# A change to a kernel

A Trainium2 kernel in raw Bass. Each change is traced through the code before it is run; then its result is given, and at the end why.

## The inputs

The reference program's inputs, by name, type and shape:

~~~text
L0_attn_x: float32 [2, 1024, 512]
L0_attn_Wq: float32 [512, 512]
L0_attn_bq: float32 [512]
L0_attn_Wk: float32 [128, 512]
L0_attn_bk: float32 [128]
L0_attn_Wv: float32 [128, 512]
L0_attn_bv: float32 [128]
L0_attn_Wo: float32 [512, 512]
L0_attn_bo: float32 [512]
L0_ffn_gate_w: float32 [1408, 512]
L0_ffn_up_w: float32 [1408, 512]
L0_ffn_down_w: float32 [512, 1408]
L0_ffn_gate_s: float32 [1408]
L0_ffn_up_s: float32 [1408]
L0_ffn_down_s: float32 [512]
~~~

## The kernel

This version passes the check below. Parts that the changes do not touch are left out, as marked.

~~~python
import itertools
from contextlib import ExitStack
import numpy as np
import concourse.bass as bass
import concourse.mybir as mybir
F32 = mybir.dt.float32
F32R = mybir.dt.float32r
BF16 = mybir.dt.bfloat16
ALU = mybir.AluOpType
ACT = mybir.ActivationFunctionType
AX = mybir.AxisListType
B, T, D = 2, 1024, 512
NKV, HD, F = 8, 16, 1408
KT = D // 128
FI = F // 128
NG = B * NKV
LEAD = 4
NP_ = 9
QPART = (0, 1, 0)
KPART = (0, 0, 1)
KEPT = 6
NC_ = 16 * len(KPART)
class Count:
    def __init__(self, sem):
        self.sem, self.v, self.after = sem, 0, {}
    def next(self, key=None, n=1):
        self.v += n
        self.after[key] = self.v
        return self.sem, n
    def at(self, key=None):
        return self.sem, self.after.get(key, 1)
class Once:
    def __init__(self, e):
        self.e, self.passed = e, {}
    def wait_ge(self, sem, value):
        if value > self.passed.get(sem, 0):
            self.passed[sem] = value
            self.e.wait_ge(sem, value)
class Blank:
    def __getattr__(self, name):
        return lambda *a, **k: self
    def __enter__(self):
        return self
    def __exit__(self, *a):
        return False
    def __lt__(self, other):
        return True
def post_ln_layer(nc, xT_d, x_d, wqk_d, wv_d, bqk_d, bv_d, wo_d, bo_d, wf_d, gs_d, us_d, ds_d,
                  cos_d, sin_d, id_d, sel_d, out_d):
    mscr = nc.dram_tensor("mscr", [2, 2, 4, 512], F32, kind="Internal").ap()
    pscr = nc.dram_tensor("pscr", [2 * 5, 2, 128, 1024], F32, kind="Internal").ap()
    vscr = nc.dram_tensor("vscr", [8, 256, 1024], F32, kind="Internal").ap()
    tscr = nc.dram_tensor("tscr", [3, 512, 512], F32, kind="Internal").ap()
    rscr = nc.dram_tensor("rscr", [8, 8, 1024], F32, kind="Internal").ap()
    with ExitStack() as ctx:
        def sb(name, shape, dt=F32):
            return ctx.enter_context(nc.sbuf_tensor(name, shape, dt))
# ... lines 58 to 71 left out
        ve = sb("ve", [128, 2, 4])
        nmx = sb("nmx", [128, 2, 32])
        msp = sb("msp", [128, 32], F32R)
        mrow = sb("mrow", [128, 2, 32])
# ... lines 76 to 81 left out
        A = sb("A", [128, 17152])
# ... lines 83 to 92 left out
        NB_ = 9216 + 512 * (NP_ - 1) + 2208 + 1024 + 6144 + 1024
# ... lines 94 to 96 left out
        def at(name, off, shape, dt=F32):
            return nc.alloc_sbuf_tensor_at(name, shape, dt, offset=base + off)
        sel = at("sel", base_a - base + 4 * 14720, [128, 6, 128], F32R)
        hi_r = [at(f"hi_r{i}", base_a - base + 4 * (11264 + 1024 * i), [128, 1024], F32R) for i in range(2)]
        lo_r = [at(f"lo_r{i}", base_a - base + 4 * (9216 + 1024 * i), [128, 1024], F32R) for i in range(2)]
        in_a = lambda c: base_a - base + 4 * c
        xl = at("xl", in_a(3072), [128, 2, KT, 512], F32R)
        xh = [at(f"xh{j}", in_a(13824 + 512 * j) if j < 6 else 86656 + 2048 * (j - 6), [128, 512], F32R)
              for j in range(8)]
        wl = [at(f"wl{m}", in_a(512 * m), [128, KT, 128], F32R) for m in range(5)]
        wh = [at(f"wh{m}", p, [128, KT, 128], F32R)
              for m, p in enumerate((84608, in_a(2048), in_a(0), in_a(512), 82560))]
        xh0 = [at(f"xh0{j}", 66176 + 2048 * j, [128, 512], F32R) for j in range(8)]
        xl0 = [at(f"xl0{j}", base_x - base + 2048 * j, [128, 512], F32R) for j in range(8)]
        wh0 = {m: at(f"wh0{m}", 82560 + 4096 * (m - 1), [128, KT, 128], F32R) for m in (1, 2, 3)}
        wl0 = {m: at(f"wl0{m}", 84608 + 4096 * (m - 1), [128, KT, 128], F32R) for m in (1, 2, 3)}
        ath = [at(f"ath{k}", in_a(3072 + 1024 * k), [128, 1024], F32R) for k in range(KT)]
        atl = [at(f"atl{k}", 66176 + 4096 * k, [128, 1024], F32R) for k in range(KT)]
        woh = at("woh", in_a(13824), [128, KT, 512], F32R)
        wol = at("wol", base_wo - base, [128, KT, 512], F32R)
        o = 0
        Qt, Kt = [], []
        for i in range(3):
            Qt.append(at(f"Qt{i}", 4 * o, [128, 2, 1024], F32R))
            Kt.append(at(f"Kt{i}", 4 * o + 8192, [128, 1024], F32R))
            o += 3072
        Pb = [Bn[:, o + 512 * i:o + 512 * i + 512] for i in range(NP_ - 1)] + [P8[:, :]]
        o += 512 * (NP_ - 1)
        Vflat = Bn[:, o:o + 2208]
        Vp = Bn[:, o:o + 2176].rearrange("p (b t v c) -> p b t v c", b=B, t=8, v=NKV)
        vo = o
        o += 2208
        pvs = [Bn[:, o + 512 * i:o + 512 * i + 512] for i in range(2)]
        o += 1024
        AT = [Bn[:, o + 1024 * i:o + 1024 * i + 1024] for i in range(6)]
        o += 6144
        RB = Bn[:, o:o + 1024]
        o += 1024
        assert o == NB_
        PSA = ctx.enter_context(nc.psum_tensor("PSA", [128, 4, 512], F32))
        PS2 = ctx.enter_context(nc.psum_tensor("PS2", [128, 3, 512], F32))
        PV = ctx.enter_context(nc.psum_tensor("PV", [128, 512], F32))
        sg = [at("sg0", 8192, [128, 512])[:, :], at("sg1", 28672, [128, 512])[:, :]]
        hTx = [[at(f"hT{p}{i}", 2048 * (2 * i + j), [128, 512], F32R) for j, p in enumerate("hl")] for i in range(2)]
        x1Tx = [[at(f"x1T{p}{n}", o + 8192 * j, [128, KT, 512], F32R) for j, p in enumerate("hl")]
                for n, o in enumerate((12288, 32 * ((base_a + 8223) // 32) - base))]
        hTz = [[at(f"hz{p}{i}", (12288 + 4096 * i if i < 4 else in_a(12800 + 1024 * (i - 4))) + 2048 * j, [128, 512], F32R)
                for j, p in enumerate("hl")] for i in range(KEPT)]
        wplace = ([32768, 34816, 10240] + [53248, 55296, 30720] + [74368, 76416, 78464] + [80512, 94848]
                  + [36864 + 2048 * j for j in range(8)] + [57344 + 2048 * j for j in range(4)]
                  + [in_a(7680 + 512 * j) for j in range(10)])
        wr = [[at(f"wr{i}_{j}", wplace[3 * i + j], [128, 512], F32R) for j in range(3)] for i in range(FI)]
        ath1 = [at(f"ath1{k}", in_a(12800 + 1024 * k), [128, 1024], F32R) for k in range(KT)]
        atl1 = [at(f"atl1{k}", 66176 + 4096 * ((4 + k) % 6), [128, 1024], F32R) for k in range(KT)]
        woh1 = [at(f"woh1{k}", p, [128, 512], F32R)
                for k, p in enumerate((in_a(6160), in_a(6672), 90752, 92800))]
        yt = [at(f"yt{j}", 12288 + 4096 * j, [128, 1024])[:, :] for j in range(2)]
        x1Tf = [at("x1Tf0", 10240, [128, KT, 512]), at("x1Tf1", 36864, [128, KT, 512])]
        hTf = [at(f"hTf{i}", 30720 + 2048 * i, [128, 512])[:, :] for i in range(3)]
        zzf = at("zzf", 30720 + 14336, [128, 4, 512])
        lowsum, lowf = at("lowsum", 80512, [128, 512])[:, :], at("lowf", 78464, [128, 512])[:, :]
        x1 = [x1a[:, :, :], x1b[:, :, :]]
        def zz(x, t):
            return A[:, 512 * t:512 * t + 512] if x else zzf[:, t, :]
        def pair_of(tile, j):
            return tile[:, 2 * j:2 * j + 2, :].rearrange("p j c -> p (j c)")
        def bank(i):
            return PS2[:, i, :] if i < 3 else PV[:, :]
        def cols_of(i, h):
            return [t[:, 512 * h:512 * h + 512] for t in (qraw[i], qrots[i], cosT, sinT)]
        def h_parts(q):
            return hTx[q % 2] if q < 4 * FI - KEPT else hTz[q - 4 * FI + KEPT]
        counts = []
        def count(name):
            counts.append(Count(ctx.enter_context(nc.semaphore(name))))
            return counts[-1]
        def counts_of(name, keys):
            return {k: count(f"{name}{k}") for k in keys}
        landed = counts_of("l_", (
            [f"xT{h}{k}" for h in range(2) for k in range(KT)] + [f"wq{m}" for m in range(5)]
            + ["bqk", "sel", "sin0", "cos0", "sin1", "cos1", "wv", "bv", "id", "wo", "bo", "ds", "gs", "us"]
            + [f"x{b}{part}" for b in range(B) for part in range(4)] + ["xTb0", "xTb1"]
            + [f"wf{i}" for i in range(FI)] + ["wo2", "wo3"]))
        parts_out = counts_of("parts_out", range(2))
        swapped_in = counts_of("swapped_in", range(2))
        rows_in = counts_of("rows_in", range(3))
        max_in = counts_of("max_in", range(3))
        max_out = counts_of("max_out", range(2))
        num_out = counts_of("num_out", range(2))
        num_in = counts_of("num_in", range(2))
        den_in, rec_out, rec_in = count("den_in"), count("rec_out"), count("rec_in")
        x1_out = counts_of("x1_out", range(1, 4))
        x1_in = counts_of("x1_in", range(1, 4))
        out_out = counts_of("out_out", range(2))
        wr_in = {(i, p): count(f"wr_in{i}_{p}") for i in range(FI) for p in range(2)}
        pe_first, pe_pick = count("pe_first"), count("pe_pick")
        pe_proj, pe_val, pe_max = count("pe_proj"), count("pe_val"), count("pe_max")
        pe_score, pe_pv, pe_out = count("pe_score"), count("pe_pv"), count("pe_out")
        pe_flag, pe_turn, pe_gate, pe_down = count("pe_flag"), count("pe_turn"), count("pe_gate"), count("pe_down")
        act_ev, act_hi, act_pick = count("act_ev"), count("act_hi"), count("act_pick")
        act_split, act_exp, act_pv = count("act_split"), count("act_exp"), count("act_pv")
        act_silu, act_h, act_x, act_parts = count("act_silu"), count("act_h"), count("act_x"), count("act_parts")
        dve_const, dve_rope, dve_lo, dve_pick = count("dve_const"), count("dve_rope"), count("dve_lo"), count("dve_pick")
        dve_val, dve_ms, dve_rec = count("dve_val"), count("dve_ms"), count("dve_rec")
        dve_max = counts_of("dve_max", range(3))
        dve_y, dve_st, dve_x1, dve_flag = count("dve_y"), count("dve_st"), count("dve_x1"), count("dve_flag")
        dve_gate, dve_h, dve_x, dve_z = count("dve_gate"), count("dve_h"), count("dve_x"), count("dve_z")
        dve_out, dve_turn, dve_parts = count("dve_out"), count("dve_turn"), count("dve_parts")
        pool_ms = count("pool_ms")
        pool_one, pool_cs, pool_rope = count("pool_one"), count("pool_cs"), count("pool_rope")
        pool_split, pool_xb, pool_at = count("pool_split"), count("pool_xb"), count("pool_at")
        pool_low, pool_ve, pool_add = count("pool_low"), count("pool_ve"), count("pool_add")
        U = 16 * NG
        SPLIT = U - 12
        HELD = 4 * FI - KEPT
        stream = [(n, qt, g) for n in range(NG) for qh in range(2) for qt in range(4 * qh, 4 * qh + 4)
                  for g in (2, 0, 3, 1)]
        jobs = [(0, 1), (0, 2), (0, 3), (1, 4), (1, 0), (1, 1), (1, 2), (1, 3)]
        project_at = {(1, 10): 2, (4, 10): 3, (5, 2): 4, (6, 2): 5, (8, 2): 6, (8, 10): 7}
        rope_end = {(0, 2): (0, "h0"), (0, 4): (0, "h1"), (0, 5): (0, "out"),
                    (0, 6): (1, "rope"), (0, 10): (1, "h0"), (0, 12): (1, "h1"), (0, 13): (1, "out")}
        for at_u, j in project_at.items():
            u0 = 16 * at_u[0] + at_u[1] + 8
            rope_end.update({divmod(u0, 16): (j, "h0"), divmod(u0 + 2, 16): (j, "h1"), divmod(u0 + 3, 16): (j, "out")})
        values_at = (2, 10)
        out_at = {(10, 2): 0, (10, 10): 1, (11, 2): 2, (11, 10): 3}
        norm_at = {(10, 10): 0, (11, 2): 1, (11, 10): 2}
        recip_at = {(2, 13): 0, (4, 13): 1, (6, 5): 2, (8, 5): 3, (10, 5): 4, (12, 5): 5, (14, 5): 6}
        divide_at = {divmod(16 * n + v + 6, 16): kc for (n, v), kc in recip_at.items()}
        gather_at = {(n, {0: 13}.get(n, 5)): n + 2 for n in range(NG - 2)}
        x_at = {(part // 2, 8 * (part % 2)): (0, part) for part in range(4)}
        x_at.update({(2 + part // 2, 5 + 8 * (part % 2)): (1, part) for part in range(4)})
        ffn_at, low_at = {}, {}
        for i in range(FI):
            ffn_at.setdefault(divmod((181, 184, 189, 192, 204, 205, 207, 209, 221, 223, 228)[i], 16), []).append(i)
            low_at.setdefault(divmod(180 + 8 * (1, 1, 2, 3, 4, 4, 5, 5, 6, 6, 7)[i], 16), []).append(i)
        before_flag = 508
        crosswise = (0, 2, 1, 3)
        def p_index(c):
            return c % NP_ if c < 4 * SPLIT else (c + 4) % (NP_ - 1)
        p_user, p_before = {}, {}
        for c in range(4 * U):
            p_before[c] = p_user.get(p_index(c))
            p_user[p_index(c)] = c
        def slot_of(k):
            return k % 3 if k <= 20 else (k + (k >= before_flag)) % 2
        def by_halves(k):
            return k >= 24
        def last_steps(hh):
            return sorted({slot_of(k): k for k in range(16 * hh, 16 * hh + 16)}.values())
        def joined(hh):
            return hh >= 1
        def apart(hh):
            return 1 <= hh < 2 * NG - 1
        def low_max(hh):
            return (pool_ms if apart(hh) else dve_ms).at(("low", hh))
        def whole(hh):
            if joined(hh):
                return [dve_ms.at(("join", hh))]
            return [dve_max[slot_of(k)].at(k) for k in last_steps(hh)]
        def slot_pair(s):
            return PSA[:, 2 * s:2 * s + 2, :] if s < 2 else PS2[:, 0:2, :]
        score_bank = {}
        for c in range(4 * SPLIT):
            score_bank[c] = len(score_bank) % 3
        oldest = len(score_bank)
        last_ring = [oldest % 3, (oldest + 1) % 3, (oldest + 2) % 3, 4, 5]
        for i, (u, g) in enumerate(itertools.product(range(SPLIT, U), crosswise)):
            score_bank[4 * u + g] = last_ring[i % 5]
        def score_tile(i):
            return PS2[:, i, :] if i < 3 else PSA[:, i - 4, :]
        def free_banks(u):
            last = score_bank[4 * u + 1]
            return (last + 1) % 3, last
        def ffn_slots(x):
            if x:
                order = [("turn", 0), ("turn", 1), 0, 1, *range(3, FI + 6), ("out", 0), ("out", 1), FI + 6,
                         ("out", 2), ("out", 3), *range(FI + 7, 4 * FI)]
            else:
                order = [("turn", 0), ("turn", 1)]
                for q in range(4 * FI):
                    tb, i = divmod(q, FI)
                    order += [q, *([("out", 2 * q - 6), ("out", 2 * q - 5)] if q in (3, 4) else ())]
                    order += [("turn", 2 * tb + 2 + (i == 6))] if i in (4, 6) and tb < 3 else []
            slots = {what: (513 + j) % 2 for j, what in enumerate(order)}
            if x:
                slots["turn", 1] = slots["turn", 0]
            return slots
        def stays(x):
            return HELD if x else 4 * FI - 2
        def gate_pairs(x, tb, i, j, k):
            if x:
                return [(wr[i][j][:, 128 * k:128 * k + 128], t[:, k, :]) for t in x1Tx[tb % 2]]
            return [(wf[:, i, j, 128 * k:128 * k + 128], x1Tf[tb % 2][:, k, :])]
        def gate_bank(x, q, j):
            if x and q == 2:
                return PS2[:, score_bank[4 * U - 3 + j], :]
            return PSA[:, 2 * ffn_slots(x)[q] + j, :]
        def fill_series():
            return {u: 2 for u in range(U - 8, U)}
        def steps_done(u):
            return min(2 * LEAD + 16 + 2 * (u + 1), len(stream))
        def tensor(e):
            w = Once(e)
            bank_free, slot_free = [None] * 6, [None] * 3
            first_half_free = [None] * 3
            def clear(point):
                if point:
                    w.wait_ge(*point)
            def product(ps, b, m, h, k, first, last, done=None):
                if b == 0 and m in (0, 4):
                    w.wait_ge(*landed[f"wq{m}"].at())
                    w.wait_ge(*landed[f"xT{h}{k}"].at())
                    pairs = [(wqk[:, m, k, :], xT[:, h, k, :])]
                elif b == 0:
                    w.wait_ge(*pool_split.at(("x0", h, k)))
                    w.wait_ge(*pool_split.at(("w0", m)))
                    pairs = [(v[m][:, k, :], t[4 * h + k][:, :]) for v, t in ((wh0, xh0), (wl0, xh0), (wh0, xl0))]
                else:
                    w.wait_ge(*pool_split.at(("x", h)))
                    w.wait_ge(*pool_split.at(("w", m)))
                    hi, lo = xh[4 * h + k][:, :], xl[:, h, k, :]
                    pairs = [(wh[m][:, k, :], hi), (wl[m][:, k, :], hi), (wh[m][:, k, :], lo)]
                for i, (v, t) in enumerate(pairs):
                    end = i == len(pairs) - 1
                    op = e.matmul(ps, v, t, start=first and i == 0, stop=last and end)
                    if end and done:
                        op.then_inc(*done)
            def fill(i, h, *ks):
                for k in ks:
                    done = pe_first.next((i, h)) if k == KT - 1 else None
                    product(PSA[:, 2 * i + h, :], 0, (4, 0)[i], h, k, k == 0, k == KT - 1, done)
            def pick(i, h, m0, ps, point):
                w.wait_ge(*point)
                w.wait_ge(*act_pick.at("sel"))
                c = slice(512 * h, 512 * h + 512)
                e.matmul(ps, sel[:, m0, :], hi_r[i][:, c], start=True, stop=False)
                e.matmul(ps, sel[:, m0 + 1, :], lo_r[i][:, c], start=False, stop=True).then_inc(
                    *pe_pick.next((i, h, m0)))
            def project_half(j, h, i, ks):
                b, m = jobs[j]
                clear(bank_free[i])
                for k in ks:
                    done = pe_proj.next((b, m, h)) if k == KT - 1 else None
                    product(bank(i), b, m, h, k, k == 0, k == KT - 1, done)
                if ks[-1] == KT - 1:
                    bank_free[i] = act_ev.at((b, m, h))
            def value_rows(b, t, i, ks=range(KT)):
                h = t // 4
                w.wait_ge(*landed["wv"].at())
                if b == 0:
                    for k in range(KT):
                        w.wait_ge(*landed[f"xT{h}{k}"].at())
                else:
                    w.wait_ge(*landed[f"xTb{h}"].at())
                clear(bank_free[i])
                c = slice(128 * (t % 4), 128 * (t % 4) + 128)
                for k in ks:
                    op = e.matmul(bank(i)[:, c], xT[:, h, k, c], wv[:, k, :], start=(k == 0), stop=(k == KT - 1))
                if t % 4 == 3 and k == KT - 1:
                    op.then_inc(*pe_val.next((b, h)))
                    bank_free[i] = dve_val.at((b, h))
            def maxima_half(j):
                if j >= 2 * len(stream):
                    return
                k, h = divmod(j, 2)
                n, qt, g = stream[k]
                s = slot_of(k)
                clear(first_half_free[s] if h == 0 and first_half_free[s] else slot_free[s])
                if h == 0:
                    if n == 0:
                        for point in first_rows[qt // 4]:
                            w.wait_ge(*point)
                    else:
                        w.wait_ge(*rows_in[n % 3].at(n))
                p = 64 * (g // 2)
                op = e.matmul(slot_pair(s)[:, h, :], Qt[n % 3][p:p + NC_, g % 2, 128 * qt:128 * qt + 128],
                              Kt[n % 3][p:p + NC_, 512 * h:512 * h + 512], start=True, stop=True)
                if h == 0 and by_halves(k):
                    op.then_inc(*pe_max.next((k, 0)))
                if h == 1:
                    op.then_inc(*pe_max.next(k))
                    slot_free[s] = dve_max[s].at(k)
                    first_half_free[s] = dve_max[s].at((k, 0)) if by_halves(k) else None
            def scores(u, g):
                n, v = divmod(u, 16)
                qh, kt = divmod(v, 8)
                c = 4 * u + g
                i = score_bank[c]
                clear(bank_free[i])
                w.wait_ge(*max_in[n % 3].at(2 * n + qh))
                if n == 0:
                    for point in first_rows[qh]:
# ... lines 390 to 440 left out
            def flag_sum():
                s = before_flag % 2
                clear(slot_free[s])
                w.wait_ge(*dve_flag.at("max"))
                w.wait_ge(*dve_const.at())
                e.matmul(slot_pair(s)[0:1, 0, 0:1], lowb[:, :], ones[:, :], start=True, stop=True).then_inc(*pe_flag.next())
                slot_free[s], first_half_free[s] = dve_flag.at("flag"), None
# ... lines 448 to 508 left out
            def feed_forward(x):
                series = fill_series() if x else {}
                done = 0
                bank_free[4], bank_free[5] = first_half_free[0] or slot_free[0], slot_free[0]
                for u in range(SPLIT, U):
                    for g in crosswise:
                        scores(u, g)
                    if x and u in (SPLIT, SPLIT + 2):
                        turn_rows(x, 0, (u - SPLIT) // 2)
                    for _ in range(series.get(u, 0)):
                        gate_products(x, 0, done, done + 1)
# ... lines 520 to 533 left out
                for q in range(2 if x else 0, 4 * FI):
                    tb, i = divmod(q, FI)
                    if not x or q >= 4:
                        gate_products(x, q, 0, 16 if x else 8)
                    first_out = FI + 5 if x else 3
# ... lines 539 to 573 left out
            def advance(times):
                for _ in range(times):
                    maxima_half(next(halves))
            def pick_last(a):
                clear(bank_free[3])
                pick(1, 1, 2 + 2 * a, bank(3), pool_cs.at("lo"))
                bank_free[3] = act_pick.at(("q", 1, a))
# ... lines 581 to 600 left out
            def background(u):
# ... lines 602 to 608 left out
                if at_u in out_at:
                    t2 = out_at[at_u]
                    out_project(False, 0, t2, [bank(i) for i in pair], [bank_free[i] for i in pair])
                    for j, i in enumerate(pair):
                        bank_free[i] = dve_y.at((False, 0, 2 * t2 + j))
            for u in range(SPLIT):
                at_u = divmod(u, 16)
                for g in range(4):
# ... lines 617 to 640 left out
        def scalar(e):
            w = Once(e)
            def load(dst, src, name):
                e.dma_start(dst, src).then_inc(*landed[name].next(n=16))
            def evacuate_last():
                raw, qrot, _, _ = cols_of(1, 1)
                w.wait_ge(*pe_first.at((1, 1)))
                w.wait_ge(*landed["bqk"].at())
                e.activation(raw, PSA[:, 3, :], ACT.Identity, bias=bqk[:, 0:1]).then_inc(*act_ev.next(("first", 1, 1)))
            def swap_last():
                raw, qrot, _, _ = cols_of(1, 1)
                w.wait_ge(*act_ev.at(("first", 1, 1)))
                for p in (0, 64):
                    e.copy(qrot[64 - p:128 - p, :], raw[p:p + 64, :]).then_inc(*act_ev.next("swapped"))
            def round_first(i, h, point):
                w.wait_ge(*point)
                e.copy(hi_r[i][:, 512 * h:512 * h + 512], cols_of(i, h)[0]).then_inc(*act_hi.next(("first", i, h)))
            def place(dst, src, point, key):
                w.wait_ge(*point)
                e.copy(dst, src).then_inc(*act_pick.next(key))
            def round_w(m):
                w.wait_ge(*landed[f"wq{m}"].at())
                e.copy(wh0[m][:, :, :], wqk[:, m]).then_inc(*act_split.next(("w0", m)))
            def round_x(*js):
                for j in js:
                    h, k = divmod(j, KT)
                    w.wait_ge(*landed[f"xT{h}{k}"].at())
                    e.copy(xh0[j][:, :], xT[:, h, k, :]).then_inc(*act_split.next(("x0", h, k)))
# ... lines 669 to 679 left out
            def round_half(j, h):
                c = slice(512 * h, 512 * h + 512)
                w.wait_ge(*pool_rope.at((j, "rope")))
                e.copy(qrots[j % 2][:, c].bitcast(F32R), qraw[j % 2][:, c]).then_inc(*act_hi.next((j, h)))
            def exponent(u, g):
                c = 4 * u + g
                w.wait_ge(*pe_score.at(c))
                if p_before[c] is not None:
                    w.wait_ge(*pe_pv.at(p_before[c] // 4))
                e.activation(Pb[p_index(c)], score_tile(score_bank[c]), ACT.Exp, scale=0.25).then_inc(*act_exp.next(c))
            def finish(u):
                if u % 8 == 7:
                    h = u // 8
                    w.wait_ge(*pe_pv.at(u))
                    if h >= 2:
                        w.wait_ge(*num_out[h % 2].at(h - 2))
                    e.copy(pvs[h % 2], PV[:, :]).then_inc(*act_pv.next(h))
# ... lines 697 to 708 left out
            def free_of_attention():
                w.wait_ge(*pe_pv.at(U - 1))
                w.wait_ge(*num_out[0].at(2 * NG - 2))
                w.wait_ge(*num_out[1].at(2 * NG - 1))
# ... lines 713 to 732 left out
            def round_x1(tb, *ks):
                for k in ks:
                    w.wait_ge(*x1_in[tb].at())
                    hi, lo = x1Tx[tb % 2]
                    e.copy(hi[:, k, :], lo[:, k, :].bitcast(F32)).then_inc(*act_x.next(("x", tb, k)))
            def round_rows(k):
                w.wait_ge(*pool_at.at(4 + k))
                for i in ((8,), (9,), (9, 10), (10,))[k]:
                    for p in range(2):
                        w.wait_ge(*wr_in[i, p].at())
                e.copy(ath1[k][:, :], AT[(4 + k) % 6]).then_inc(*act_parts.next(("rows", k)))
            def round_out(k):
                w.wait_ge(*landed["wo3"].at())
                w.wait_ge(*pool_at.at(7))
                for p in range(2):
                    w.wait_ge(*wr_in[4, p].at())
                e.copy(woh1[k][:, :], wo[:, k, :]).then_inc(*act_parts.next(("out", k)))
            def feed_forward(x):
                for u in range(SPLIT, U):
                    for g in crosswise:
                        exponent(u, g)
# ... lines 754 to 806 left out
            evacuate_raw(1, 1, 3)
            for u in range(SPLIT):
                at_u = divmod(u, 16)
                for g in range(4):
# ... lines 811 to 829 left out
        def vector(e):
            w = Once(e)
            before_ln = []
            def turn_pairs(i, h):
                raw, qrot, cos, sin = cols_of(i, h)
                ps, m = PSA[:, 2 * i + h, :], (4, 0)[i]
                w.wait_ge(*pe_first.at((i, h)))
                w.wait_ge(*landed["bqk"].at())
                w.wait_ge(*landed[f"sin{h}"].at())
                w.wait_ge(*landed[f"cos{h}"].at())
                for p in (0, 64):
                    e.scalar_tensor_tensor(out=qrot[64 - p:128 - p, :], in0=ps[p:p + 64, :], scalar=bqk[p:p + 64, m:m + 1],
                                           in1=sin[p:p + 64, :], op0=ALU.add, op1=ALU.mult).then_inc(
                        *dve_rope.next(("swap", i, h)))
                e.scalar_tensor_tensor(out=raw, in0=ps, scalar=bqk[:, m:m + 1], in1=cos, op0=ALU.add, op1=ALU.mult).then_inc(
                    *dve_rope.next(("cos", i, h)))
                w.wait_ge(*dve_rope.at(("cos", i, h)))
                e.tensor_tensor(raw, raw, qrot, ALU.subtract).then_inc(*dve_rope.next((i, h)))
            def low_first(i, h):
                c = slice(512 * h, 512 * h + 512)
                w.wait_ge(*act_hi.at(("first", i, h)))
                e.tensor_tensor(lo_r[i][:, c], cols_of(i, h)[0], hi_r[i][:, c].bitcast(F32), ALU.subtract).then_inc(
                    *dve_lo.next((i, h)))
            def place(dst, src, point, key):
                w.wait_ge(*point)
                e.tensor_copy(dst, src).then_inc(*dve_pick.next(key))
            def add_values(b, h, i):
                w.wait_ge(*pe_val.at((b, h)))
                w.wait_ge(*landed["bv"].at())
                w.wait_ge(*pool_one.at())
                e.tensor_tensor(
                    Vp[:, b, 4 * h:4 * h + 4, :, 0:HD], bank(i).rearrange("p (t v c) -> p t v c", t=4, v=NKV),
                    bv[:, :].rearrange("p (o v c) -> p o v c", o=1, v=NKV).to_broadcast([128, 4, NKV, HD]),
                    ALU.add).then_inc(*dve_val.next((b, h)))
            def maximum(k, halves=(0, 1)):
# ... lines 865 to 871 left out
                if by_halves(k):
                    for h in halves:
                        w.wait_ge(*pe_max.at((k, 0) if h == 0 else k))
                        col = nmx[:, hh % 2, c0 + 16 * (h == 0):c0 + 16 * (h == 0) + 1]
                        e.tensor_reduce(col, slot_pair(s)[:, h, :], AX.X, ALU.max, negate=True).then_inc(
                            *dve_max[s].next((k, 0) if h == 0 else k))
                else:
                    w.wait_ge(*pe_max.at(k))
                    e.tensor_reduce(nmx[:, hh % 2, c0:c0 + 1], slot_pair(s), AX.XY, ALU.max, negate=True).then_inc(
                        *dve_max[s].next(k))
                if 1 in halves and k % 16 == 15 and not apart(hh):
# ... lines 883 to 890 left out
            def join_max(hh):
                for k in last_steps(hh):
                    w.wait_ge(*dve_max[slot_of(k)].at(k))
                top, rest = (nmx[:, hh % 2, c:c + 16].rearrange("p (g t) -> p g t", t=4)[:, :, (2 if hh == 1 else 0):4]
                             for c in (0, 16))
                e.tensor_tensor(top, top, rest, ALU.min).then_inc(*dve_ms.next(("join", hh)))
            def split_max(hh):
                top = nmx[:, hh % 2, 0:16]
                for point in whole(hh):
                    w.wait_ge(*point)
# ... lines 901 to 906 left out
            def turn_max(hh):
                w.wait_ge(*low_max(hh))
                if hh >= 2:
                    w.wait_ge(*max_out[hh % 2].at(hh - 2))
                e.transpose(mrow[:, hh % 2, :], msp[:, :].bitcast(F32)).then_inc(*dve_ms.next(("turn", hh)))
            def reciprocal(kc):
                w.wait_ge(*den_in.at(kc))
                if kc >= 1:
                    w.wait_ge(*rec_out.at(kc - 1))
                e.reciprocal(rn[:, :], dn[:, :]).then_inc(*dve_rec.next(kc))
            def measure_rows(src, points, key):
                for point in points + before_ln:
                    w.wait_ge(*point)
                for j, row in enumerate(src):
                    e.bn_stats(st[:, j, :], row).then_inc(*dve_st.next(("stats", key)))
                w.wait_ge(*dve_st.at(("stats", key)))
                for j in range(len(src)):
                    e.bn_aggr(mv[:, j, :], st[:, j, :]).then_inc(*dve_st.next(("aggr", key)))
            def scale_rows(rows, key, done, done_key):
                w.wait_ge(*pool_ve.at(("pow", key)))
                for j, row in enumerate(rows):
                    e.tensor_scalar(row, row, mv[:, j, 0:1], ve[:, 1, j:j + 1], ALU.subtract, ALU.mult).then_inc(
                        *done.next(done_key))
                before_ln[:] = [done.at(done_key)]
            def rows_of(b, t2):
                return [x1[b][:, 2 * t2 + j, :] for j in range(2)]
            def first_norm(x, b, t2):
                key = (x and b == 1, b, t2)
                measure_rows(rows_of(b, t2), [dve_y.at((x and b == 1, b, 2 * t2 + 1))], key)
                scale_rows(rows_of(b, t2), key, dve_x1, key)
            def add_rows(x, b, t2, banks):
                for j, row in enumerate(rows_of(b, t2)):
                    w.wait_ge(*pe_out.at((x, b, 2 * t2 + j)))
                    w.wait_ge(*pool_xb.at((b, 7)))
                    e.tensor_tensor(row, row, banks[j], ALU.add).then_inc(*dve_y.next((x, b, 2 * t2 + j)))
# ... lines 942 to 952 left out
            def turn_blocks(b, t2, y, *points):
                w.wait_ge(*dve_x1.at((b == 1, b, t2)))
                for point in points:
                    w.wait_ge(*point)
                for j in range(2):
                    e.transpose(y[:, 512 * j:512 * j + 512], x1[b][:, 2 * t2 + j, :]).then_inc(
                        *dve_turn.next((2 * b + t2 // 2, t2 % 2)))
# ... lines 960 to 963 left out
                out = sg[q % 2]
                if not x:
                    free_of_attention()
                    out = hTf[q % 3]
                    if q >= 3:
                        w.wait_ge(*pe_down.at((x, q - 3)))
                e.scalar_tensor_tensor(out=out, in0=gate_bank(x, q, 1), scalar=us[:, i:i + 1], in1=sg[q % 2],
                                       op0=ALU.mult, op1=ALU.mult).then_inc(*dve_gate.next((x, q)))
            def free_of_attention():
                w.wait_ge(*act_exp.at(4 * U - 1))
                w.wait_ge(*pe_pv.at(U - 1))
                w.wait_ge(*num_out[0].at(2 * NG - 2))
                w.wait_ge(*num_out[1].at(2 * NG - 1))
            def low_h(q):
                if q >= HELD:
                    w.wait_ge(*pe_gate.at((True, 3 * FI - 1)))
                    w.wait_ge(*pe_out.at((True, 1, 7)))
                    for i in (8, 9):
                        for p in range(2):
                            w.wait_ge(*wr_in[i, p].at())
                elif q >= 2:
                    w.wait_ge(*pe_down.at((True, q - 2)))
                hi, lo = h_parts(q)
                w.wait_ge(*act_h.at(q))
                e.tensor_tensor(lo[:, :], sg[q % 2], hi[:, :].bitcast(F32), ALU.subtract).then_inc(*dve_h.next((True, q)))
            def low_x1(tb, *ks):
                for k in ks:
                    hi, lo = x1Tx[tb % 2]
                    w.wait_ge(*act_x.at(("x", tb, k)))
                    w.wait_ge(*x1_in[tb].at())
                    e.tensor_tensor(lo[:, k, :], lo[:, k, :].bitcast(F32), hi[:, k, :].bitcast(F32),
                                    ALU.subtract).then_inc(*dve_x.next(("x", tb, k)))
            def low_rows(k):
                w.wait_ge(*act_parts.at(("rows", k)))
                e.tensor_tensor(atl1[k][:, :], AT[(4 + k) % 6], ath1[k][:, :].bitcast(F32), ALU.subtract).then_inc(
                    *dve_parts.next(("rows", k)))
            def low_out(k):
                w.wait_ge(*act_parts.at(("out", k)))
                e.tensor_tensor(wol[:, k, :], wo[:, k, :], woh1[k][:, :].bitcast(F32), ALU.subtract).then_inc(
                    *dve_parts.next(("out", k)))
            def scale_down(x, tb):
                w.wait_ge(*pe_down.at((x, tb * FI + FI - 1)))
                w.wait_ge(*landed["ds"].at())
                if x:
                    for i in range(2):
                        for p in range(2):
                            w.wait_ge(*wr_in[i, p].at())
                for t in range(4):
                    if tb >= 1:
                        w.wait_ge(*out_out[t // 2].at((x, tb - 1)))
                    e.tensor_tensor(zz(x, t), bank(t), ds[:, :], ALU.mult).then_inc(*dve_z.next((x, "scale", tb, t)))
            def add_x1(x, tb):
                for t in range(4):
                    w.wait_ge(*dve_z.at((x, "scale", tb, t)))
                    e.tensor_tensor(zz(x, t), zz(x, t), x1[tb // 2][:, 4 * (tb % 2) + t, :], ALU.add).then_inc(
                        *dve_z.next((x, "add", tb)))
                measure_rows([zz(x, t) for t in range(4)], [dve_z.at((x, "add", tb))], (x, "z", tb))
            def last_scale(x, t):
                w.wait_ge(*pe_down.at((x, "last", t)))
                w.wait_ge(*out_out[t // 2].at((x, 2)))
                e.tensor_tensor(zz(x, t), bank(t), ds[:, :], ALU.mult).then_inc(*dve_z.next((x, "scale", 3, t)))
                if t == 3:
                    w.wait_ge(*dve_z.at((x, "scale", 3, t)))
                    e.tensor_tensor(zz(x, t), zz(x, t), x1[1][:, 4 + t, :], ALU.add).then_inc(*dve_z.next((x, "last", t)))
            def last_measure(x, t):
                w.wait_ge(*(dve_z if t == 3 else pool_add).at((x, "last", t)))
                e.bn_stats(st[:, t, :], zz(x, t)).then_inc(*dve_st.next((x, "stats", t)))
                w.wait_ge(*dve_st.at((x, "stats", t)))
                e.bn_aggr(mv[:, t, :], st[:, t, :]).then_inc(*dve_st.next((x, "aggr", t)))
                if t == 3:
                    w.wait_ge(*dve_st.at((x, "aggr", t)))
                    e.tensor_scalar(ve[:, 0, t:t + 1], mv[:, t, 1:2], 1e-5, None, ALU.add).then_inc(*dve_st.next((x, "eps")))
            def last_rows(x, t):
                w.wait_ge(*pool_ve.at((x, "pow", t)))
                e.tensor_scalar(zz(x, t), zz(x, t), mv[:, t, 0:1], ve[:, 1, t:t + 1], ALU.subtract,
                                ALU.mult).then_inc(*dve_out.next((x, 3, t)))
            def feed_forward(x):
                for u in range(SPLIT, U):
                    if x and u in (SPLIT, SPLIT + 2):
                        turn_rows(0, (u - SPLIT) // 2)
                    if u == U - 9:
                        first_norm(x, 0, 3)
                    if x and u in (U - 8, U - 7):
                        turn_blocks(0, u - U + 10, pair_of(wo, u - U + 8), landed["wo2"].at())
                if x:
                    gate(x, 0)
                    gate(x, 1)
                    low_h(0)
                    low_h(1)
                    reciprocal(7)
                    gate(x, 2)
                else:
                    reciprocal(7)
                for q in range(2 if x else 0, 4 * FI):
                    tb, i = divmod(q, FI)
                    if not x or q >= 3:
                        gate(x, q)
                    if x:
                        low_h(q)
                    if tb >= 1 and i == 1:
                        add_x1(x, tb - 1)
                    if tb >= 1 and i == 2:
                        scale_rows([zz(x, t) for t in range(4)], (x, "z", tb - 1), dve_out, (x, tb - 1))
                    if x and q in (8, 9, 19, 20, 30, 31):
                        first = 2 * (q in (9, 20, 31))
                        low_x1(1 + (q >= 19) + (q >= 30), first, first + 1)
                    if x and q in (8, 9):
                        low_rows(q - 8)
                    if x and q == 10:
                        low_rows(2)
                        low_rows(3)
                    if x and 12 <= q < 12 + KT:
                        low_out(q - 12)
                    if x and q == 17:
                        for j in range(2):
                            turn_blocks(1, j, yt[j], pe_gate.at((x, FI - 1)))
                    if x and q == 18:
                        for j in range(2):
                            turn_blocks(1, 2 + j, pair_of(wo, j), pe_out.at((x, 1, 7)))
                    first_out = FI + 5 if x else 3
                    if q in (first_out, first_out + 1):
                        for t2 in (2 * (q - first_out), 2 * (q - first_out) + 1):
                            s = ffn_slots(x)["out", t2]
                            add_rows(x, 1, t2, [PSA[:, 2 * s + j, :] for j in range(2)])
                            first_norm(x, 1, t2)
                    if i == 0 and tb >= 1:
                        scale_down(x, tb - 1)
                w.wait_ge(*landed["ds"].at())
                for point in before_ln:
                    w.wait_ge(*point)
                last_scale(x, 0)
                last_scale(x, 1)
                last_measure(x, 0)
                last_scale(x, 2)
                last_measure(x, 1)
                last_rows(x, 0)
                last_measure(x, 2)
                last_scale(x, 3)
                last_measure(x, 3)
                for t in range(1, 4):
                    last_rows(x, t)
            for i in range(3):
                for p in (32, 96):
                    e.memset(Kt[i][p:p + 18, :].bitcast(F32), 1.0).then_inc(*dve_const.next())
            e.memset(ones[:, :], 1.0).then_inc(*dve_const.next())
            e.memset(half[:, :], -0.5).then_inc(*dve_const.next())
            turn_pairs(0, 0)
            turn_pairs(1, 0)
            low_first(0, 0)
            turn_pairs(0, 1)
            low_first(1, 0)
            low_first(0, 1)
            place(Qt[0][:, 1, 0:512], bank(2), pe_pick.at((1, 0, 4)), ("q", 0, 1))
            place(Kt[0][64:64 + NC_, 512:1024], PSA[64:64 + NC_, 1, :], pe_pick.at((0, 1, 0)), ("k", 1))
            steps = itertools.count()
            for k in range(8 + LEAD):
                maximum(next(steps))
                maximum(next(steps))
                if k in (1, 6):
                    add_values(0, k // 6, 3 - k // 6)
            for u in range(SPLIT):
                at_u = divmod(u, 16)
                maximum(next(steps))
                k = next(steps)
                if at_u in norm_at:
                    first_norm(False, 0, norm_at[at_u])
                if at_u == values_at:
                    for h, i in enumerate(free_banks(u)):
                        add_values(1, h, i)
                if at_u in out_at:
                    add_rows(False, 0, out_at[at_u], [bank(i) for i in free_banks(u)])
                maximum(k)
                if at_u in recip_at:
                    reciprocal(recip_at[at_u])
                if at_u == (15, 0):
                    w.wait_ge(*pool_low.at((FI - 1, 2)))
                    e.tensor_reduce(lowb[:, :], lowsum, AX.X, ALU.max).then_inc(*dve_flag.next("max"))
                if at_u == (15, 1):
                    w.wait_ge(*pe_flag.at())
                    e.tensor_scalar(flag[0:1, 0:1], slot_pair(before_flag % 2)[0:1, 0, 0:1], 0.0, None,
                                    ALU.is_gt).then_inc(*dve_flag.next("flag"))
                if at_u == (15, 2):
                    w.wait_ge(*dve_flag.at("flag"))
            v0, passed, ln0 = [c.v for c in counts], dict(w.passed), list(before_ln)
            low_bits = e.value_load(flag[0:1, 0:1])
            with e.If(low_bits < 1):
                feed_forward(True)
            for c, v in zip(counts, v0):
                c.v = v
            w.passed, before_ln[:] = passed, ln0
            with e.Else():
                feed_forward(False)
        def gpsimd(e):
            w = Once(e)
            def low_w(m):
                w.wait_ge(*act_split.at(("w0", m)))
                e.tensor_tensor(wl0[m][:, :, :], wqk[:, m], wh0[m][:, :, :].bitcast(F32), ALU.subtract).then_inc(
                    *pool_split.next(("w0", m)))
            def low_x(*js):
                for j in js:
                    h, k = divmod(j, KT)
                    w.wait_ge(*act_split.at(("x0", h, k)))
                    e.tensor_tensor(xl0[j][:, :], xT[:, h, k, :], xh0[j][:, :].bitcast(F32), ALU.subtract).then_inc(
                        *pool_split.next(("x0", h, k)))
            def split_max(hh):
                top = nmx[:, hh % 2, 0:16]
                for point in whole(hh):
                    w.wait_ge(*point)
                w.wait_ge(*dve_ms.at(("turn", hh - 1)))
                e.tensor_copy(msp[:, 0:16], top).then_inc(*pool_ms.next(("high", hh)))
                w.wait_ge(*pool_ms.at(("high", hh)))
                e.tensor_tensor(msp[:, 16:32], top, msp[:, 0:16].bitcast(F32), ALU.subtract).then_inc(
                    *pool_ms.next(("low", hh)))
            def rope(j):
                b, m = jobs[j]
                raw, qrot = qraw[j % 2], qrots[j % 2]
                w.wait_ge(*act_ev.at((b, m, 1)))
                w.wait_ge(*swapped_in[j % 2].at(j))
                for h in range(2):
                    w.wait_ge(*landed[f"cos{h}"].at())
                    w.wait_ge(*landed[f"sin{h}"].at())
                e.tensor_tensor(raw, raw, cosT, ALU.mult).then_inc(*pool_rope.next((j, "cos")))
                e.tensor_tensor(qrot, qrot, sinT, ALU.mult).then_inc(*pool_rope.next((j, "sin")))
                w.wait_ge(*pool_rope.at((j, "sin")))
                e.tensor_tensor(raw, raw, qrot, ALU.add).then_inc(*pool_rope.next((j, "rope")))
            def low_half(j, h):
                raw, qrot = (t[j % 2][:, 512 * h:512 * h + 512] for t in (qraw, qrots))
                w.wait_ge(*act_hi.at((j, h)))
                e.tensor_tensor(raw, raw, qrot, ALU.subtract).then_inc(*pool_rope.next((j, h)))
            def split(src, hi, lo, key):
                e.tensor_copy(hi, src).then_inc(*pool_split.next(("hi", key)))
                w.wait_ge(*pool_split.at(("hi", key)))
                e.tensor_tensor(lo, src, hi.bitcast(F32), ALU.subtract).then_inc(*pool_split.next(key))
            def split_x(h, u):
                w.wait_ge(*landed[f"xTb{h}"].at())
                w.wait_ge(*pe_val.at((1, 1)))
                w.wait_ge(*pe_pv.at(u - 1))
                for k in range(KT):
                    split(xT[:, h, k, :], xh[4 * h + k][:, :], xl[:, h, k, :], ("x", h))
            def split_w(m, u):
                w.wait_ge(*landed[f"wq{m}"].at())
                w.wait_ge(*(pe_first.at(((0 if m == 4 else 1), 1)) if m in (0, 4) else pe_proj.at((0, m, 1))))
                if m in (1, 2, 3):
                    w.wait_ge(*pe_proj.at((1, (4, 0, 1)[m - 1], 1)))
                w.wait_ge(*pe_pv.at(u - 1))
                split(wqk[:, m], wh[m][:, :, :], wl[m][:, :, :], ("w", m))
            def split_at(k, u):
                w.wait_ge(*pool_at.at(k))
                w.wait_ge(*pe_proj.at((1, 3, 1)))
                w.wait_ge(*pe_pv.at(u - 1))
                split(AT[k], ath[k][:, :], atl[k][:, :], ("at", k))
            def split_wo(k, u):
                w.wait_ge(*landed["wo"].at())
                w.wait_ge(*pe_proj.at((1, 3, 1)))
                w.wait_ge(*pe_pv.at(u - 1))
                split(wo[:, k, :], woh[:, k, :], wol[:, k, :], ("wo", k))
            def add_bo(b, u):
                w.wait_ge(*landed["bo"].at())
                w.wait_ge(*pe_pv.at(u - 1))
                for t in range(8):
                    w.wait_ge(*landed[f"x{b}{t // 2}"].at())
                    e.tensor_tensor(x1[b][:, t, :], x1[b][:, t, :], bo, ALU.add).then_inc(*pool_xb.next((b, t)))
            def divide(kc):
                w.wait_ge(*rec_in.at(kc))
                w.wait_ge(*num_in[kc % 2].at(kc))
                e.tensor_tensor(AT[kc % 6], AT[kc % 6], RB, ALU.mult).then_inc(*pool_at.next(kc))
            def add_low(i, u):
                low = wf[:, i].rearrange("p j c -> p (j c)").bitcast(mybir.dt.uint16).rearrange(
                    "p (j c two) -> p j c two", j=3, two=2)
                w.wait_ge(*landed[f"wf{i}"].at())
                w.wait_ge(*pe_pv.at(u - 1))
                if i == 0:
                    w.wait_ge(*pe_out.at((False, 0, 7)))
                for j in range(3):
                    if (i, j) == (0, 0):
                        e.tensor_copy(lowsum, low[:, j, :, 0]).then_inc(*pool_low.next((i, j)))
                        continue
                    w.wait_ge(*pool_low.at((i, j - 1) if j else (i - 1, 2)))
                    e.tensor_copy(lowf, low[:, j, :, 0]).then_inc(*pool_low.next(("part", i, j)))
                    w.wait_ge(*pool_low.at(("part", i, j)))
                    e.tensor_tensor(lowsum, lowsum, lowf, ALU.add).then_inc(*pool_low.next((i, j)))
            def spread_of(n, key):
                w.wait_ge(*dve_st.at(("aggr", key)))
                w.wait_ge(*dve_const.at())
                e.tensor_scalar(ve[:, 0, 0:n], mv[:, 0:n, 1], 1e-5, None, ALU.add).then_inc(*pool_ve.next(("eps", key)))
                w.wait_ge(*pool_ve.at(("eps", key)))
                e.tensor_tensor(ve[:, 1, 0:n], ve[:, 0, 0:n], half[:, 0:n], ALU.pow).then_inc(*pool_ve.next(("pow", key)))
            def last_add(x, t):
                w.wait_ge(*dve_z.at((x, "scale", 3, t)))
                e.tensor_tensor(zz(x, t), zz(x, t), x1[1][:, 4 + t, :], ALU.add).then_inc(*pool_add.next((x, "last", t)))
            def last_spread(x, t):
# ... lines 1255 to 1302 left out
            rope(0)
            for u in range(SPLIT):
                at_u = divmod(u, 16)
                if at_u in norm_at:
# ... lines 1307 to 1348 left out
        def sync(e):
            w = Once(e)
            def load(dst, src, name):
                e.dma_start(dst, src).then_inc(*landed[name].next(n=16))
            def load_rows(h):
                for k in range(KT):
                    load(xT[:, h, k, :], xT_d[0, h, :, k, :], f"xT{h}{k}")
            def load_angles(h):
                c = slice(512 * h, 512 * h + 512)
                load(sinT[:, c], sin_d[:, c], f"sin{h}")
                load(cosT[:, c], cos_d[:, c], f"cos{h}")
            def write_parts(b, m, i, hi, lo):
                e.dma_start(pscr[5 * b + m, 0], hi).then_inc(*parts_out[i].next((b, m), 16))
                e.dma_start(pscr[5 * b + m, 1], lo).then_inc(*parts_out[i].next((b, m), 16))
            def swap_halves(j):
                b, m = jobs[j]
                w.wait_ge(*act_ev.at((b, m, 1)))
                raw, qrot = qraw[j % 2], qrots[j % 2]
                e.dma_start(qrot[0:64, :], raw[64:128, :]).then_inc(*swapped_in[j % 2].next(j, 16))
                e.dma_start(qrot[64:128, :], raw[0:64, :]).then_inc(*swapped_in[j % 2].next(j, 16))
            def parts_of(b, m):
                if b == 0 and m in (0, 4):
                    return parts_out[(4, 0).index(m)].at((b, m))
                return parts_out[jobs.index((b, m)) % 2].at((b, m))
# ... lines 1373 to 1422 left out
            def write_reciprocal(kc):
                w.wait_ge(*dve_rec.at(kc))
                e.dma_start(rscr[kc].rearrange("h (a c) -> (h a) c", c=64), rn[:, :]).then_inc(*rec_out.next(kc, 16))
            def read_reciprocal(kc):
                w.wait_ge(*rec_out.at(kc))
                if kc >= 1:
                    w.wait_ge(*pool_at.at(kc - 1))
                e.dma_start(RB, rscr[kc].rearrange("(h o) t -> h o t", o=1).to_broadcast([8, 16, 1024])).then_inc(
                    *rec_in.next(kc, 16))
            def copy_weights(i, part, *points):
                w.wait_ge(*landed[f"wf{i}"].at())
                for point in points:
                    w.wait_ge(*point)
                for j in ((0, 1), (2,))[part]:
                    e.dma_start(wr[i][j][:, :].bitcast(F32), wf[:, i, j]).then_inc(*wr_in[i, part].next(n=16))
            def write_blocks(b, t2, y):
                tb, pair = 2 * b + t2 // 2, t2 % 2
                w.wait_ge(*dve_turn.at((tb, pair)))
                out = tscr[tb - 1, 256 * pair:256 * pair + 256, :].rearrange("(j p) c -> p j c", p=128)
                e.dma_start(out, y.rearrange("p (j c) -> p j c", j=2)).then_inc(*x1_out[tb].next(pair, 16))
            def read_blocks(tb, *points):
                w.wait_ge(*x1_out[tb].at(1))
                for point in points:
                    w.wait_ge(*point)
                src = tscr[tb - 1].rearrange("(a i) (k b j) -> b i k a j", i=32, b=4, j=32)
                for g in range(4):
                    dst = x1Tx[tb % 2][1][32 * g:32 * g + 32, :, :].bitcast(F32).rearrange("p k (a j) -> p k a j", j=32)
                    e.dma_start(dst, src[g]).then_inc(*x1_in[tb].next(n=16))
            def store(x, tb, t, point, key):
                w.wait_ge(*point)
                t0 = 512 * tb + 128 * t
                e.dma_start(out_d[t0:t0 + 128, :], zz(x, t)).then_inc(*out_out[t // 2].next(key, 16))
            def feed_forward(x):
                for u in range(SPLIT, U):
                    finish(u - 1)
                    if x and u in (U - 8, U - 7):
# ... lines 1459 to 1530 left out
            swap_halves(1)
            for u in range(SPLIT):
                at_u = divmod(u, 16)
                if u % 8 == 4:
                    write_max(steps_done(u) // 16 - 1)
                if u == SPLIT - 1:
                    write_max(2 * NG - 1)
                if u >= 1:
# ... lines 1539 to 1611 left out
def kernel(**inputs):
# ... lines 1613 to 1647 left out
    args = [nc.dram_tensor(k, v.shape, mybir.dt.from_np(v.dtype), kind="ExternalInput").ap()
            for k, v in arrays.items()]
    out = nc.dram_tensor("out_dram", (B * T, D), F32, kind="ExternalOutput").ap()
# ... lines 1651 to 1654 left out
~~~

## The check

Each version is built for the chip and then run in the instruction-level simulator with its race detector on. The run must end, and the outputs must be finite and agree with the reference within bounds. A version can fail by a data race, a semaphore race, a deadlock, NaN or inf, wrong values, a read of memory that it has not written, or a refusal by the build. The simulator fills memory that was never written with NaN and refuses most reads of bytes that still belong to an earlier tile.

## Change 1, to the kernel above

~~~diff
--- before.py
+++ after.py
@@ -241,7 +241,7 @@
         def slot_of(k):
             return k % 3 if k <= 20 else (k + (k >= before_flag)) % 2
         def by_halves(k):
-            return k >= 24
+            return k >= 24 and k % 16 != 7
         def last_steps(hh):
             return sorted({slot_of(k): k for k in range(16 * hh, 16 * hh + 16)}.values())
         def joined(hh):
@@ -1106,6 +1106,7 @@
                 for p in (32, 96):
                     e.memset(Kt[i][p:p + 18, :].bitcast(F32), 1.0).then_inc(*dve_const.next())
             e.memset(ones[:, :], 1.0).then_inc(*dve_const.next())
+            e.memset(nmx[:, :, 16:32], 3.0e38).then_inc(*dve_const.next())
             e.memset(half[:, :], -0.5).then_inc(*dve_const.next())
             turn_pairs(0, 0)
             turn_pairs(1, 0)
~~~

### Trace

1. The hunks.
 - Hunk 1: `by_halves(k)` now also needs `k % 16 != 7`. It touches steps k = 39, 55, ..., 503 (23 was already False), the `pe_max` and `dve_max` counts, slots PSA[0:2] and PSA[2:4], and which `nmx` columns are written.
 - Hunk 2: a Vector memset of `nmx[:, :, 16:32]` to 3.0e38, with one more `dve_const` increment, between the `ones` and `half` memsets.

2. PE side of hunk 1, k = 39. `slot_of(39)` = 39 % 2 = 1. At h = 0, step 37 (by halves) left `first_half_free[1]` = `dve_max[1].at((37, 0))`, so that is cleared; `if h == 0 and by_halves(k)` now skips the increment. At h = 1 `slot_free[1]` = `dve_max[1].at(37)` is cleared, and `pe_max.next(39)` is attached to the second matmul. Then `slot_free[1] = dve_max[s].at(39)` and `first_half_free[1] = None`. Step 41 at h = 0 therefore falls to `slot_free[1]`, the whole reduce of 39. Both banks are released before being overwritten.

3. Vector side, k = 39. The else branch waits `pe_max.at(39)` and reduces `slot_pair(1)` over XY into column c0, then increments `dve_max[1]` once under key 39. Does the h = 0 matmul lack a completion signal? The Trainium skill's TensorE page states that matmuls complete in program order, so the second one's increment covers the first. This branch already serves k < 24 on the same PSA shapes.

4. Could a wait still name the missing key (39, 0), for which `at` would return 1? In the printed code `(k, 0)` is named in `maxima_half` under `by_halves(k)` and in `maximum` under the same test. `feed_forward` uses `first_half_free[0] or slot_free[0]` after the last steps, 510 and 511, whose residues are 14 and 15. `flag_sum` at 508 sets None itself. Values are counted through `next`, so both sides lose the same increments.

5. Could it deadlock? PE's half 0 of step 41 now waits for Vector's whole step 39, which needs only PE's halves of 39, issued earlier. Every printed Vector call is `maximum(next(steps))` or `maximum(k)` with default halves, so no Vector work sits between the two halves of one step. No cycle arises.

6. Which value does `join_max` see in the unwritten second column? It takes the `min` of columns c and c + 16 of negated maxima. Residue 7 is always qt % 4 = 1 and the fourth g, 1. The view `(g t)` with t = 4 implies c0 = 4 * 1 + 1 = 5, partner 21. The c0 line is left out, but the join's `2 if hh == 1` fits that layout: 24..31 are qt % 4 = 2 and 3. Residue 7 keeps the same (qt % 4, g) in every hh.

7. Would column 21 hold a stale maximum? Only steps of residue 7 address it, and none is by halves any more: 7 and 23 never were, and 39 onward are now excluded. Both parities `hh % 2` are covered by the `:` in the memset. So min(x, 3.0e38) = x for every score, and 3.0e38 is finite in fp32. For hh = 1 the join skips t = 0 and 1. The other partner columns get fresh writes: in hh = 2, k = 32..38 and 40..47. The value is right.

8. Is the memset ordered before the join's read? It is one of Vector's first instructions. The join waits `dve_max[slot_of(k)].at(k)`, increments of later Vector instructions, and Vector is strict FIFO per the Trainium skill's TensorE page. That page's FIFO statement concerns the queue; the Vector page warns that a same-engine read-after-write needs a semaphore or an intervening op. Here `turn_pairs` already waits on `dve_rope.at(("cos", 0, 0))`, produced after the memset, and hundreds of ops lie between. The read cannot overtake it.

9. Does the extra `dve_const` count break a consumer? Increments go from 6 + 1 + 1 = 8 to 9. Printed consumers `flag_sum` and `spread_of` use `dve_const.at()`, the last recorded value, so they ask for 9, and `half` is still the last memset. The pass that fills `after` is left out; no printed constant 8 exists.

10. Operand legality: `nmx` is [128, 2, 32] fp32 in SBUF, so the slice is 128 partitions by 2 runs of 16, an ordinary Vector memset. No space is added. Readers through `split_max` take `nmx[:, hh % 2, 0:16]` only.

11. The riskiest new access is the join's read of column 21 holding 3.0e38; it is closed by the new memset line and by residue 7 never being split. The remaining doubt lies in left-out lines of `maximum`. The forecast is that the version will pass.

Verdict before the run: it passes the check (chance of passing: 88 in 100).

### Result

The version passed the check. It also gave the right result on a Trainium2 chip.

## Why change 1 passed

A near version read memory that it had not written, or went out of bounds:

~~~text
RuntimeError: Attempt to read data for sbuf tensor nmx (id: 19) accessed memory that's partially uninitialized
~~~

From that version to this one:

~~~diff
--- before.py
+++ after.py
@@ -242,5 +242,5 @@
             return k % 3 if k <= 20 else (k + (k >= before_flag)) % 2
         def by_halves(k):
-            return k >= 24 and (k % 16 != 7 or k >= 4 * SPLIT)
+            return k >= 24 and k % 16 != 7
         def last_steps(hh):
             return sorted({slot_of(k): k for k in range(16 * hh, 16 * hh + 16)}.values())
@@ -1107,4 +1107,5 @@
                     e.memset(Kt[i][p:p + 18, :].bitcast(F32), 1.0).then_inc(*dve_const.next())
             e.memset(ones[:, :], 1.0).then_inc(*dve_const.next())
+            e.memset(nmx[:, :, 16:32], 3.0e38).then_inc(*dve_const.next())
             e.memset(half[:, :], -0.5).then_inc(*dve_const.next())
             turn_pairs(0, 0)
~~~

The easiest place to break is `join_max`. It does `e.tensor_tensor(top, top, rest, ALU.min)`, where `rest` covers nmx columns 16 to 31. From hh = 2 on it takes all four t positions, while residue 7 is no longer split: its else branch writes only `nmx[:, hh % 2, c0:c0 + 1]`. By the join's `(g t)` view, residue 7 (qt % 4 = 1, g = 1) is column 5 with partner 21; the c0 line itself is left out. Only a split residue-7 step could write column 21, and none is left.

The added `e.memset(nmx[:, :, 16:32], 3.0e38)` fills that partner in both parities. The maxima are stored negated, so `min` with 3.0e38 returns the reduced value unchanged.

The near version's extra clause `k >= 4 * SPLIT` is dead: SPLIT = 244, so it asks for k >= 976, and the last step is 511. Its `by_halves` therefore equals this one, and the memset is the only effective difference. Its message, a partly uninitialized read of nmx, likely comes from the join at hh = 2; it names the tensor but not the instruction. The deciding rule, that bytes must be written before they are read, comes from the check and the message.

The trace in hindsight. The forecast was right. Step 7 decided it, with step 6 placing the unwritten partner at column 21. Step 1 is false where it lists "slots PSA[0:2] and PSA[2:4]": every affected step from 39 to 503 is odd and below 508, so `slot_of` gives 1 and only PSA[2:4] is touched. Step 8 overstates with "hundreds of ops": the printed Vector code issues only about a hundred between the memset and the join at hh = 2, though its ordering argument holds all the same. The other numbers recount correctly: `dve_const` goes from 8 to 9, steps 510 and 511 have residues 14 and 15, and hh = 2 keeps 32 to 38 and 40 to 47 split. The column number in step 6 rested on the left-out c0 line, and step 9 on the left-out pass that fills `after`. The near version's message supports an unwritten partner column, and the result closes the doubt over `maximum` and the new count.

To carry over. When a step stops writing one of two partial results, check every later combine that still reads the dropped slot, and find a write of the operation's neutral value in every buffer parity before it.
